# A change to a kernel

A Trainium2 kernel in raw Bass. Each change is traced through the code before it is run; then its result is given, and at the end why.

## The inputs

From the reference program:

~~~python
kernel_name = 'mk_cond_resid_d2_seqx_r2_fda650'
_drawn_inputs = setup_inputs
def setup_inputs(seed: int=0):
    np.random.seed(seed)
    _w = jnp.asarray
    def _rec_inputs():
        import jax
        import jax.numpy as jnp
        _rk = jax.random.key(seed)
        x = -0.000125 + 0.9999 * jax.random.normal(jax.random.fold_in(_rk, 1), (32, 512, 512), jnp.float32)
        _lenS = 512 - jax.random.randint(jax.random.fold_in(_rk, 7), (32,), 0, max(1, 512 // 4) + 1, jnp.int32)
        _lenS2 = 512 - jax.random.randint(jax.random.fold_in(_rk, 8), (32,), 0, max(1, 512 // 4) + 1, jnp.int32)
        cond_1024 = 0.00513981 + 1.0024 * jax.random.normal(jax.random.fold_in(_rk, 11), (32, 512), jnp.float32)
        return (x, cond_1024)
    x, cond_1024 = _rec_inputs()
    def _L0_cond_setup():
        import jax, jax.numpy as jnp
        import numpy as np
        IN_FEATURES = 512
        OUT_FEATURES = 512
        BATCH = 32
        SEQ = 512
        EPS = 1e-08
        key = jax.random.key(seed)
        k1, k2, k3 = jax.random.split(key, 3)
        Efou = jax.random.normal(k1, (BATCH, SEQ, IN_FEATURES), dtype=jnp.float32)
        y = jax.random.normal(k2, (BATCH, IN_FEATURES), dtype=jnp.float32)
        weight = jax.random.normal(k3, (IN_FEATURES, OUT_FEATURES), dtype=jnp.float32)
        return {'Efou': Efou, 'y': y, 'weight': weight}
    _L0_cond_all = _L0_cond_setup()
    _L0_cond_in = {k: v for k, v in _L0_cond_all.items() if k in ('weight',)}
    del _L0_cond_all
    def _L1_cond_setup():
        import jax, jax.numpy as jnp
        import numpy as np
        N, T, D, H = (64, 256, 512, 512)
        key = jax.random.key(seed)
        k1, k2, k3, k4 = jax.random.split(key, 4)
        x = jax.random.normal(k1, (N, T, D), dtype=jnp.float32)
        h0 = jax.random.normal(k2, (N, H), dtype=jnp.float32)
        Wx = jax.random.normal(k3, (D, H), dtype=jnp.float32) / jnp.sqrt(jnp.float32(D))
        Wh = jax.random.normal(k4, (H, H), dtype=jnp.float32) / jnp.sqrt(jnp.float32(H))
        b = jnp.zeros((H,), dtype=jnp.float32)
        return {'x': x, 'h0': h0, 'Wx': Wx, 'Wh': Wh, 'b': b}
    _L1_cond_all = _L1_cond_setup()
    _L1_cond_in = {k: v for k, v in _L1_cond_all.items() if k in ('Wx', 'Wh', 'b')}
    del _L1_cond_all
    return {'x': x, 'cond_1024': cond_1024, 'L0_cond_weight': _L0_cond_in['weight'], 'L1_cond_Wx': _L1_cond_in['Wx'], 'L1_cond_Wh': _L1_cond_in['Wh'], 'L1_cond_b': _L1_cond_in['b']}
def setup_inputs(seed=0):
    import zlib
    import numpy as np
    out = dict(_drawn_inputs(seed))
    spreads = {'L1_cond_b': (0.0, 0.1)}
    factors = {}
    for name, (base, spread) in spreads.items():
        noise = np.random.default_rng([zlib.crc32(name.encode()), seed]).standard_normal(out[name].shape)
        drawn = base * np.exp(spread * noise) if base else spread * noise
        out[name] = jnp.asarray(drawn.astype(out[name].dtype))
    for name, factor in factors.items():
        out[name] = (out[name] * factor).astype(out[name].dtype)
    return out
~~~

## The kernel

This version passes the check below. Parts that the changes do not touch are left out, as marked.

~~~python
from contextlib import ExitStack
import concourse.bass as bass
from concourse import mybir
F32 = mybir.dt.float32
F16 = mybir.dt.float16
BF16 = mybir.dt.bfloat16
I32 = mybir.dt.int32
ALU = mybir.AluOpType
ACT = mybir.ActivationFunctionType
AXIS = mybir.AxisListType
G = 32
NJ = 4
NC = 4
STEPS = 16
QT = 4
NQ = STEPS // QT
HALF = STEPS // 2
PARTS = 2
PC = NC // PARTS
PW = PC * G
NX = 3
DMA = 16
EPS = 1e-8
W_UP = 14
X1_UP = 10
XS_UP = 16.0
P_MIN, P_MAX = 2.0 ** -100, 2.0 ** 126
PAIRED = 3
H_UP = 15
WH_MIN = 2.0 ** -40
EXPONENT = 0x7F800000
def build(nc, x, cond, w0, wx, wh, bias, out):
    B, SEQ, D = x.shape
    assert B == G and D == NJ * 128 and SEQ % STEPS == 0
    NB = SEQ // STEPS
    COLS = STEPS * B
    SCALE = 1.0 / float(D) ** 0.5
# ... lines 38 to 40 left out
    def weight_rows(w):
        return w.rearrange("(j k p) n -> j p k n", j=NJ, k=NC)
    with ExitStack() as ctx:
        def sb(name, shape, dt=F32):
            return ctx.enter_context(nc.sbuf_tensor(name, shape, dt))
        def bank(name):
            return ctx.enter_context(nc.psum_tensor(name, [128, 512], F32))
        def sem(name):
            return ctx.enter_context(nc.semaphore(name))
        w0_sb = sb("w0_sb", [128, NC, D])
        w0_sq = sb("w0_sq", [128, NC, D])
        wx_sb = sb("wx_sb", [128, NC, D])
        wh_sb = sb("wh_sb", [128, NC, D])
# ... lines 54 to 72 left out
        warm = sb("warm", [128, 512], F16)
        wtop_c = sb("wtop_c", [128, 4, G])
        wtop_r = sb("wtop_r", [128, 4, G])
        wtop = sb("wtop", [128, 4], BF16)
        wheld = sb("wheld", [128, 4])
        wp = sb("wp", [128, 4])
        wup = sb("wup", [128, 4])
        xmax = sb("xmax", [128, STEPS])
        xtop_c = sb("xtop_c", [128, G])
        xtop_r = sb("xtop_r", [128, G])
        xtop = sb("xtop", [128, 1], BF16)
        xheld = sb("xheld", [128, 1])
        xp = sb("xp", [128, 1])
        x1_up = sb("x1_up", [128, 2])
        xw_down = sb("xw_down", [128, 2])
        wh_hi = sb("wh_hi", [128, PC, D], F16)
        wh_lo = sb("wh_lo", [128, PC, D], F16)
        h_hi = sb("h_hi", [128, 2, PC, B], F16)
        h_lo = sb("h_lo", [128, 2, PC, B], F16)
        z_up = sb("z_up", [128, 1])
        z_down = sb("z_down", [128, 1])
        wpz = sb("wpz", [128, 1])
        bias_s = sb("bias_s", [128, NC, G])
        x_in = sb("x_in", [128, NX, STEPS, 128])
        x_t = sb("x_t", [128, 2, NC, STEPS, B])
        xs0 = sb("xs0", [128, NC, STEPS, B])
        xs = sb("xs", [128, 2, STEPS, B])
        xs_hi = sb("xs_hi", [128, NC, COLS], F16)
        xs_lo = sb("xs_lo", [128, NC, COLS], F16)
        yd = sb("yd", [128, 2, STEPS, B])
        x1_t = sb("x1_t", [128, 2, NC, STEPS, B])
        x1_s = sb("x1_s", [128, 2, COLS])
        x1_hi = sb("x1_hi", [128, NC, COLS], F16)
        x1_lo = sb("x1_lo", [128, NC, COLS], F16)
        xwb_t = sb("xwb_t", [128, 2, COLS])
        xwb = sb("xwb", [128, 2, STEPS, 128])
        h_t = sb("h_t", [128, STEPS, NC, B])
# ... lines 110 to 113 left out
        sum_ps = bank("sum_ps")
# ... lines 115 to 137 left out
        wx_lo_done = sem("wx_lo_done")
# ... lines 139 to 145 left out
        xtop_summed = sem("xtop_summed")
# ... lines 147 to 153 left out
        x_half = [sem(f"x_half{i}") for i in range(2)]
        xs_scaled = sem("xs_scaled")
        xs_hi_done = sem("xs_hi_done")
        xs_lo_done = sem("xs_lo_done")
        y_done = sem("y_done")
        yd_done = sem("yd_done")
        x1_done = sem("x1_done")
        x1_s_done = sem("x1_s_done")
        x1_hi_done = sem("x1_hi_done")
        x1_lo_done = sem("x1_lo_done")
        xw_done = sem("xw_done")
        xwb_done = sem("xwb_done")
        xwb_turned = sem("xwb_turned")
        whtop_step = sem("whtop_step")
        z_up_step = sem("z_up_step")
        wh_scaled = sem("wh_scaled")
        wh_hi_done = sem("wh_hi_done")
        wh_lo_done = sem("wh_lo_done")
        h_hi_done = sem("h_hi_done")
        h_lo_done = sem("h_lo_done")
        z_product = sem("z_product")
        z_marked = sem("z_marked")
        z_seeded = sem("z_seeded")
        h_done = sem("h_done")
        h_turned = sem("h_turned")
        o_summed = sem("o_summed")
        x1_turned = sem("x1_turned")
        o_last_done = sem("o_last_done")
        o_stored = [sem(f"o_stored{q}") for q in range(NQ)]
        def live(m):
            return 0 <= m < NB
        WX_AT = [0, 1, 2, 4]
        LATE_AT = [6, 7, 8, 10]
        def after(eng, semaphore, count):
            if count > 0:
                eng.wait_ge(semaphore, count)
        def cols(a):
            return a.rearrange("p t b -> p (t b)")
        def loads(m):
            return (m // NX + 1 if m % NX else m // NX) * NJ * DMA
        def wait_loaded(eng, m):
            if m < 4:
                eng.wait_ge(x_loaded[m % NX], loads(m))
            else:
                eng.wait_ge(x_quarter[m % NX], ((m - 4) // NX + 1) * NQ * NJ * DMA)
        def maxed(m):
            return m if m <= 1 else 1 + NQ if m == 2 else 1 + NQ + HALF + STEPS * (m - 3)
        LATE = STEPS - QT
        def steps_of(m):
            return slice(0, STEPS) if m < NB - 1 else slice(0, LATE) if m == NB - 1 else slice(LATE, STEPS)
        def cols_of(m):
            return slice(B * steps_of(m).start, B * steps_of(m).stop)
        def size_of(m):
            return cols_of(m).stop - cols_of(m).start
        def x_block(m):
            return min(m, NB - 1)
        def h_rows(q):
            return w0_sb[:, q]
        def x1_rows(q):
            return cols(xs0[:, q])
        def wh_up(k):
            return w0_sq[:, k]
        def split_at(n, t):
            return STEPS * n + t - (STEPS * PAIRED - 1)
        block = ctx.enter_context(nc.Block())
        @block.sync
        def _(sp):
            def load(m):
                if not live(m):
                    return
                after(sp, x_turned, NQ * (m - NX + 1))
                for j in range(NJ):
                    sp.dma_start(x_in[G * j:G * j + G, m % NX],
                                 x_rows[j][:, STEPS * m:STEPS * m + STEPS, :]).then_inc(x_loaded[m % NX], DMA)
            def load_quarter(m, q, n, t):
                if not live(m):
                    return
                sp.wait_ge(h_turned, PARTS * (STEPS * n + t + 1))
                if q == 0:
                    after(sp, x_turned, NQ * (m - NX + 1))
                start = STEPS * m + QT * q
                for j in range(NJ):
                    sp.dma_start(x_in[G * j:G * j + G, m % NX, QT * q:QT * q + QT],
                                 x_rows[j][:, start:start + QT, :]).then_inc(x_quarter[m % NX], DMA)
            def store(m, q):
                if not live(m):
                    return
                sp.wait_ge(o_summed, NQ * m + q + 1)
                start = STEPS * m + QT * q
                for j in range(NJ):
                    sp.dma_start(out_rows[j][:, start:start + QT, :],
                                 o_r[G * j:G * j + G, q]).then_inc(o_stored[q], DMA)
            def load_first(half):
                at = HALF * half
                for j in range(NJ):
                    sp.dma_start(x_in[G * j:G * j + G, 0, at:at + HALF],
                                 x_rows[j][:, at:at + HALF, :]).then_inc(x_half[half], DMA)
            load_first(0)
            sp.wait_ge(bias_clear, 1)
# ... lines 253 to 261 left out
            for j in range(NJ):
                sp.dma_start(wh_sb[G * j:G * j + G], weight_rows(wh)[j]).then_inc(wh_in, DMA)
            sp.wait_ge(wx_in, NJ * DMA)
            load(2)
# ... lines 266 to 277 left out
            for j in range(NJ - 1):
                sp.dma_start(out_rows[j][:, SEQ - QT:SEQ - 1, :],
                             o_r[G * j:G * j + G, NQ - 1, 0:QT - 1]).then_inc(o_stored[NQ - 1], DMA)
            for q in range(NQ - 1):
                sp.wait_ge(o_stored[q], NJ * DMA * NB)
            sp.wait_ge(o_stored[NQ - 1], NJ * DMA * NB + DMA)
        @block.scalar
        def _(act):
            act.dma_start(cond_r[:, :], cond_rows).then_inc(cond_in, DMA)
            for j in range(NJ):
                act.dma_start(w0_sb[G * j:G * j + G], weight_rows(w0)[j]).then_inc(w0_in, DMA)
            act.wait_ge(probe_clear, 1)
            nc.scalar.activation(table_probe[:, 0:1], table_probe[:, 0:1], ACT.Sqrt).then_inc(probe_rooted, 1)
            def high_w(w, w_sb, w_hi, k, hi_done):
                if k == 0:
                    act.wait_ge(w_up_done, 1 if w == 0 else 2)
                nc.scalar.activation(w_hi[:, k], w_sb[:, k], ACT.Copy, scale=wup[:, w:w + 1]).then_inc(hi_done, 1)
            def scaled_wx(k):
                if k == 0:
                    act.wait_ge(dem_summed, 1)
                nc.scalar.activation(w0_sq[:, k], wx_sb[:, k], ACT.Copy, scale=wup[:, 2:3]).then_inc(wx_hi_done, 1)
            def tanh(n, t):
                act.wait_ge(z_product, STEPS * n + t + 1)
                if t % QT == 0:
                    after(act, o_summed, NQ * (n - 1) + t // QT + 1)
                row = 128 * (t % QT)
                for at in range(0, 128, PW):
                    if n < PAIRED:
                        nc.scalar.activation(h_rows(t // QT)[:, row + at:row + at + PW], z[t % 2][:, at:at + PW],
                                             ACT.Tanh).then_inc(h_done, 1)
                    else:
                        nc.scalar.activation(h_rows(t // QT)[:, row + at:row + at + PW], z[t % 2][:, at:at + PW],
                                             ACT.Tanh, scale=z_down[:, 0:1]).then_inc(h_done, 1)
            def h_high(n, t):
                i = split_at(n, t)
                act.wait_ge(h_turned, PARTS * (STEPS * n + t + 2))
                nc.scalar.activation(h_hi[:, i % 2], h_t[:, t, NC - PC:NC], ACT.Copy, scale=2.0 ** H_UP).then_inc(h_hi_done, 1)
            def scaled_wh(k):
                if k == 0:
                    act.wait_ge(wx_lo_done, NC)
                    act.wait_ge(z_up_step, 3)
                nc.scalar.activation(wh_up(k), wh_sb[:, k], ACT.Copy, scale=z_up[:, 0:1]).then_inc(wh_scaled, 1)
            def high_wh(k):
                act.wait_ge(w_up_done, 3)
                nc.scalar.activation(wh_hi[:, k], wh_sb[:, NC - PC + k], ACT.Copy, scale=wup[:, 3:4]).then_inc(wh_hi_done, 1)
            def xs_high(m, c):
                act.wait_ge(xs_scaled, NC * (m - 1) + c + 1)
                if c == 0:
                    act.wait_ge(y_done, NC * m)
                nc.scalar.activation(xs_hi[:, c], cols(xs[:, c % 2]), ACT.Copy).then_inc(xs_hi_done, 1)
            def x1_high(m, c):
                act.wait_ge(x1_done, NC * m + c + 1)
                if c == 0:
                    act.wait_ge(xw_done, NC * m)
                    act.wait_ge(x1_up_done, m)
                up = x1_up[:, m % 2:m % 2 + 1]
                nc.scalar.activation(x1_hi[:, c], cols(x1_t[:, m % 2, c]), ACT.Copy, scale=up).then_inc(x1_hi_done, 1)
                after(act, x1_lo_done, NC * (m - 1) + c - 1)
                nc.scalar.activation(x1_s[:, c % 2], cols(x1_t[:, m % 2, c]), ACT.Copy, scale=up).then_inc(x1_s_done, 1)
            def add_bias(m, c):
                act.wait_ge(xw_done, NC * m + c + 1)
                after(act, xwb_turned, NC * m + c - 1)
                if m == 0:
                    nc.scalar.activation(xwb_t[:, c % 2], xw_ps[c % 3][:, :], ACT.Identity,
                                         bias=bias_t[:, c, 0:1]).then_inc(xwb_done, 1)
                    return
                size, held = size_of(m), x_block(m)
                if c == 0:
                    act.wait_ge(xw_down_done, held)
                biased = bias_s if m >= PAIRED else bias_t
                nc.scalar.activation(xwb_t[:, c % 2, 0:size], xw_ps[c % 3][:, 0:size], ACT.Identity, bias=biased[:, c, 0:1],
                                     scale=xw_down[:, held % 2:held % 2 + 1]).then_inc(xwb_done, 1)
            def window(n):
                ahead, nxt = n + 2, n + 1
                for t in range(STEPS):
                    tanh(n, t)
                    if split_at(n, t) >= 0 and (n, t) != (NB - 1, STEPS - 1):
                        h_high(n, t)
                    if n == PAIRED - 1 and t < PC:
                        scaled_wh(t)
                        high_wh(t)
                    if live(nxt) and t in (1, 3, 5, 7):
                        x1_high(nxt, t // 2)
                    if n == 0 and t in WX_AT:
                        high_w(2, wx_sb, wx_hi, WX_AT.index(t), wx_hi_done)
                        scaled_wx(WX_AT.index(t))
                    if live(ahead) and t in (10, 11, 12, 13):
                        xs_high(ahead, t - 10)
                    if live(nxt) and t in (10, 11, 12, 13):
                        add_bias(nxt, t - 10)
                    if n == NB - 1 and t in LATE_AT:
                        add_bias(NB, LATE_AT.index(t))
            act.wait_ge(w0_in, NJ * DMA)
            for k in range(NC):
                nc.scalar.activation(w0_sq[:, k], w0_sb[:, k], ACT.Square).then_inc(w0_squared, 1)
            act.wait_ge(dem_step, 1)
            nc.scalar.activation(dem_0[:, :], dem_s[:, :], ACT.Sqrt).then_inc(dem_root, 1)
            act.wait_ge(probe_rooted, 1)
            nc.scalar.activation(table_probe[:, 1:2], table_probe[:, 0:1], ACT.Tanh)
            for k in range(NC):
                high_w(0, w0_sb, w0_hi, k, w0_hi_done)
            act.wait_ge(bias_done, 1)
            xs_high(1, 0)
            xs_high(1, 1)
# ... lines 382 to 387 left out
            for n in range(NB):
                window(n)
            act.wait_ge(o_summed, NQ * NB)
            j = NJ - 1
            act.dma_start(out_rows[j][:, SEQ - QT:SEQ - 1, :],
                          o_r[G * j:G * j + G, NQ - 1, 0:QT - 1]).then_inc(o_stored[NQ - 1], DMA)
            act.wait_ge(o_last_done, 1)
            act.dma_start(out_rows[:, :, SEQ - 1], o_r[:, NQ - 1, QT - 1]).then_inc(o_stored[NQ - 1], DMA)
        @block.gpsimd
        def _(pool):
            nc.gpsimd.memset(warm[:, :], 0.0).then_inc(warm_clear, 1)
            def w_low(w_hi, w_lo, k, hi_done, lo_done):
                pool.wait_ge(hi_done, 2 * k + 2)
                nc.gpsimd.tensor_tensor(w_lo[:, k], w0_sq[:, k], w_hi[:, k], ALU.subtract).then_inc(lo_done, 1)
            def sum_x1(m, c):
                pool.wait_ge(yd_done, NC * m + c + 1)
                if c == 0:
                    after(pool, x1_turned, NQ * (m - 1))
                nc.gpsimd.tensor_tensor(x1_t[:, m % 2, c], yd[:, c % 2], x_t[:, m % 2, c], ALU.add).then_inc(x1_done, 1)
            def x1_low(m, c):
                pool.wait_ge(x1_s_done, NC * (m - 1) + c + 1)
                nc.gpsimd.tensor_tensor(x1_lo[:, c], x1_s[:, c % 2], x1_hi[:, c], ALU.subtract).then_inc(x1_lo_done, 1)
            def scale_x(m, c):
                if c == 0:
                    pool.wait_ge(x_turned, NQ * m + NQ)
                    pool.wait_ge(ys_s_done, m)
                after(pool, xs_lo_done, NC * (m - 1) + c - 1)
                nc.gpsimd.tensor_tensor(xs[:, c % 2], x_t[:, m % 2, c],
                                        ys_s[:, c:c + 1, :].broadcast_to([128, STEPS, B]), ALU.mult).then_inc(xs_scaled, 1)
            def xs_low(m, c):
                pool.wait_ge(xs_hi_done, NC * (m - 1) + c + 1)
                nc.gpsimd.tensor_tensor(xs_lo[:, c], cols(xs[:, c % 2]), xs_hi[:, c], ALU.subtract).then_inc(xs_lo_done, 1)
            def sum_out(m, q):
                size = 128 * (QT - 1 if (m, q) == (NB - 1, NQ - 1) else QT)
                pool.wait_ge(h_done, PARTS * (STEPS * m + QT * q + size // 128))
                pool.wait_ge(x1_turned, NQ * m + q + 1)
                after(pool, o_stored[q], NJ * DMA * m)
                nc.gpsimd.tensor_tensor(o_r[:, q].rearrange("p t c -> p (t c)")[:, 0:size], h_rows(q)[:, 0:size],
                                        x1_rows(q)[:, 0:size], ALU.add).then_inc(o_summed, 1)
# ... lines 427 to 465 left out
        def _(dve):
            def turn_x(m, q):
                if m == 0:
                    if q % 2 == 0:
                        dve.wait_ge(x_half[q // 2], NJ * DMA)
                elif q == 0:
                    wait_loaded(dve, m)
                    after(dve, x1_done, NC * (m - 1))
                nc.vector.transpose(
                    x_t[:, m % 2, :, QT * q:QT * q + QT, :].rearrange("p c t b -> p t c b"),
                    x_in[:, m % NX, QT * q:QT * q + QT, :]).then_inc(x_turned, 1)
            def max_step(m, t):
                if t == 0:
                    wait_loaded(dve, m)
                    dve.wait_ge(xtop_folded, m - 1)
                nc.vector.tensor_reduce(xmax[:, t:t + 1], x_in[:, m % NX, t, :], AXIS.X, ALU.max,
                                        apply_absolute_value=True).then_inc(x_maxed, 1)
            def max_steps(m, t):
                if t == 0:
                    wait_loaded(dve, m)
                    dve.wait_ge(xtop_folded, m - 1)
                nc.vector.tensor_reduce(xmax[:, t:t + 2], x_in[:, m % NX, t:t + 2, :], AXIS.X, ALU.max,
                                        apply_absolute_value=True).then_inc(x_maxed, 1)
            def max_quarter(m, q):
                if q == 0:
                    wait_loaded(dve, m)
                    dve.wait_ge(xtop_folded, m - 1)
                nc.vector.tensor_reduce(xmax[:, QT * q:QT * q + QT], x_in[:, m % NX, QT * q:QT * q + QT], AXIS.X, ALU.max,
                                        apply_absolute_value=True).then_inc(x_maxed, 1)
            def max_block(m):
                wait_loaded(dve, m)
                after(dve, xtop_folded, m - 1)
                nc.vector.tensor_reduce(xmax[:, :], x_in[:, m % NX], AXIS.X, ALU.max,
                                        apply_absolute_value=True).then_inc(x_maxed, 1)
            def top_fold(m):
                dve.wait_ge(x_maxed, maxed(m))
                after(dve, xtop_spread, m - 1)
                nc.vector.tensor_reduce(xtop_c[:, 0:1], xmax[:, :], AXIS.X, ALU.max).then_inc(xtop_folded, 1)
            def top_spread(m):
                dve.wait_ge(xtop_folded, m)
                after(dve, xtop_done, m - 1)
                nc.vector.transpose(xtop_r[:, :], xtop_c[:, :]).then_inc(xtop_spread, 1)
            def top_done(m):
                dve.wait_ge(xtop_spread, m)
                after(dve, xtop_summed, m - 1)
                nc.vector.tensor_reduce(xtop[:, 0:1], xtop_r[:, :], AXIS.X, ALU.max).then_inc(xtop_done, 1)
            def top_hold(m):
                dve.wait_ge(xtop_summed, m)
                after(dve, xp_done, m - 1)
                nc.vector.tensor_scalar(xheld[:, :], sum_ps[:, 0:1], P_MIN, P_MAX, ALU.max, ALU.min).then_inc(xheld_done, 1)
            def top_power(m):
                dve.wait_ge(xheld_done, m)
                after(dve, x1_up_done, m - 1)
                after(dve, dem_b_done, m - 1)
                after(dve, xw_down_done, m - 1)
                nc.vector.tensor_scalar(xp[:, :].bitcast(I32), xheld[:, :].bitcast(I32), EXPONENT, None,
                                        ALU.bitwise_and).then_inc(xp_done, 1)
            def x1_up_of(m):
                dve.wait_ge(xp_done, m)
                after(dve, x1_s_done, NC * (m - 2))
                nc.vector.tensor_scalar(x1_up[:, m % 2:m % 2 + 1].bitcast(I32), xp[:, :].bitcast(I32), -1.0,
                                        float((254 + X1_UP) << 23), ALU.mult, ALU.add).then_inc(x1_up_done, 1)
            def top_wh(k):
                if k == 0:
                    dve.wait_ge(wh_in, NJ * DMA)
                nc.vector.tensor_reduce(wtop_c[:, 3, k:k + 1], wh_sb[:, k], AXIS.X, ALU.max,
                                        apply_absolute_value=True).then_inc(whtop_step, 1)
            def z_ups():
                dve.wait_ge(w_up_done, 3)
                nc.vector.tensor_scalar(z_up[:, :], wup[:, 3:4], 2.0 ** H_UP, None, ALU.mult).then_inc(z_up_step, 1)
                nc.vector.tensor_scalar(z_down[:, :], wp[:, 3:4], 2.0 ** -(W_UP + H_UP), None, ALU.mult).then_inc(z_up_step, 1)
                dve.wait_ge(z_up_step, 2)
                nc.vector.tensor_scalar(wpz[:, :], wp[:, 2:3], z_up[:, 0:1], None, ALU.mult).then_inc(z_up_step, 1)
                nc.vector.tensor_scalar(bias_s[:, :, :].rearrange("p c b -> p (c b)"),
                                        bias_t[:, :, :].rearrange("p c b -> p (c b)"), z_up[:, 0:1], None,
                                        ALU.mult).then_inc(z_up_step, 1)
            def low_wh(k):
                dve.wait_ge(wh_hi_done, k + 1)
                nc.vector.scalar_tensor_tensor(wh_lo[:, k], wh_sb[:, NC - PC + k], wup[:, 3:4], wh_hi[:, k],
                                               ALU.mult, ALU.subtract).then_inc(wh_lo_done, 1)
            def h_low(n, t):
                i = split_at(n, t)
                dve.wait_ge(h_hi_done, i + 1)
                nc.vector.scalar_tensor_tensor(h_lo[:, i % 2], h_t[:, t, NC - PC:NC], 2.0 ** H_UP, h_hi[:, i % 2],
                                               ALU.mult, ALU.subtract).then_inc(h_lo_done, 1)
            def xw_down_of(m):
                if m == 1:
                    dve.wait_ge(wxtop_step, 5)
                after(dve, xwb_done, NC * (m - 1))
                if m == PAIRED:
                    dve.wait_ge(z_up_step, 4)
                by = wpz[:, 0:1] if m >= PAIRED else wp[:, 2:3]
                nc.vector.tensor_scalar(xw_down[:, m % 2:m % 2 + 1], xp[:, :], by, 2.0 ** -(W_UP + X1_UP),
                                        ALU.mult, ALU.mult).then_inc(xw_down_done, 1)
            def ys_scale(m):
                dve.wait_ge(x1_up_done, m)
                after(dve, xs_scaled, NC * (m - 1))
                nc.vector.tensor_scalar(ys_s[:, :, :].rearrange("p c b -> p (c b)"),
                                        ys_n[:, :, :].rearrange("p c b -> p (c b)"),
                                        x1_up[:, m % 2:m % 2 + 1], XS_UP, ALU.mult, ALU.mult).then_inc(ys_s_done, 1)
            def dem_scale(m):
                after(dve, yd_done, NC * m)
                nc.vector.tensor_scalar(dem_b[:, :, :].rearrange("p c b -> p (c b)"),
                                        dem_n[:, :, :].rearrange("p c b -> p (c b)"),
                                        xp[:, :], 2.0 * 2.0 ** -W_UP / (XS_UP * 2.0 ** X1_UP),
                                        ALU.mult, ALU.mult).then_inc(dem_b_done, 1)
            def scale_y(m, c):
                dve.wait_ge(y_done, NC * m + c + 1)
                after(dve, x1_done, NC * m + c - 1)
                by, ps = dem, xw_ps[c - 1] if c >= 2 else y_ps[c]
                if m > 0:
                    by, ps = dem_b, y_ps[c % 2]
                    dve.wait_ge(dem_b_done, m)
                nc.vector.tensor_tensor(yd[:, c % 2], ps[:, :].rearrange("p (t b) -> p t b", b=B),
                                        by[:, c:c + 1, :].broadcast_to([128, STEPS, B]), ALU.mult).then_inc(yd_done, 1)
            def turn_xwb(m, c):
                dve.wait_ge(xwb_done, NC * m + c + 1)
                nc.vector.transpose(xwb[:, x_block(m) % 2, steps_of(m), G * c:G * c + G],
                                    xwb_t[:, c % 2, 0:size_of(m)].rearrange("p (t b) -> p t b", b=B)).then_inc(xwb_turned, 1)
            def turn_x1(m, q):
                dve.wait_ge(x1_done, NC * m + NC)
                after(dve, o_summed, NQ * (m - 1) + q + 1)
                nc.vector.transpose(x1_rows(q).rearrange("p (t c) -> p t c", t=QT),
                                    x1_t[:, m % 2, :, QT * q:QT * q + QT, :].rearrange("p c t b -> p t c b")
                                    ).then_inc(x1_turned, 1)
            def seed(n, t):
                if t == 0:
                    dve.wait_ge(xwb_turned, NC * n + NC)
                if n == NB - 1 and t == LATE:
                    dve.wait_ge(xwb_turned, NC * NB + NC)
                if STEPS * n + t < 2:
                    dve.wait_ge(z_marked, 2)
                else:
                    dve.wait_ge(h_done, PARTS * (STEPS * n + t - 1))
                nc.vector.tensor_copy(z[t % 2][:, 0:128], xwb[:, n % 2, t]).then_inc(z_seeded, 1)
            def window(n):
                far, ahead, nxt = n + 3, n + 2, n + 1
                for t in range(STEPS):
                    if t < STEPS - 1:
                        seed(n, t + 1)
                    elif live(nxt):
                        seed(nxt, 0)
                    if 0 < n < PAIRED:
                        max_step(far, t)
                    if n == 0 and t >= HALF:
                        max_steps(far, 2 * (t - HALF))
                    if n == NB - 1 and t == STEPS - 1:
                        break
                    for part in range(PARTS):
                        dve.wait_ge(h_done, PARTS * (STEPS * n + t) + part + 1)
                        row = 128 * (t % QT) + PW * part
                        nc.vector.transpose(h_t[:, t, PC * part:PC * part + PC].rearrange("p c b -> p (c b)"),
                                            h_rows(t // QT)[:, row:row + PW]).then_inc(h_turned, 1)
                    if n >= PAIRED and live(far):
                        max_step(far, t)
                    if split_at(n, t) >= 0:
                        h_low(n, t)
                    if live(nxt) and t in (0, 2, 4, 6):
                        scale_y(nxt, t // 2)
                    if live(ahead) and t in (1, 3, 5, 7):
                        turn_x(ahead, t // 2)
                    if n == 0 and t == 1:
                        turn_x1(0, 0)
                    if t in (8, 9, 10):
                        turn_x1(n, t - 7)
                    if t == 15 and live(nxt):
                        turn_x1(nxt, 0)
                    if live(nxt) and t in (11, 12, 13, 14):
# ... lines 634 to 658 left out
                    if live(far) and t == 15:
                        top_fold(far)
                    if n == 0 and 9 <= t < 9 + NC:
                        top_wh(t - 9)
                    if n == 0 and t == 13:
                        top_turn(3, 4, whtop_step, NC)
                    if n == 0 and t == 14:
                        top_groups(3, 4, whtop_step, NC + 1)
                    if n == 1 and t == 5:
                        w_held(3, 4, whtop_step, 3, WH_MIN)
                        w_power(3, 4, whtop_step, NC + 3)
                    if n == 1 and t == 6:
                        w_up(3, 4, whtop_step, NC + 4)
                    if n == 1 and t == 7:
                        z_ups()
                    if n == PAIRED - 1 and t in (4, 5):
                        low_wh(t - 4)
            nc.vector.memset(bias_r[:, :], 0.0).then_inc(bias_clear, 1)
            nc.vector.memset(table_probe[:, :], 0.0).then_inc(probe_clear, 1)
            nc.vector.memset(wtop_c[:, :, :], 0.0).then_inc(tops_clear, 1)
            nc.vector.memset(xtop_c[:, :], 0.0).then_inc(tops_clear, 1)
            nc.vector.memset(ones[:, :], 1.0).then_inc(tops_clear, 1)
            dve.wait_ge(cond_in, DMA)
            h_start = h_t[:, STEPS - 1].rearrange("p c b -> p (c b)")
            nc.vector.transpose(h_start, cond_r[:, :]).then_inc(h_turned, PARTS)
            dve.wait_ge(h_turned, PARTS)
            ys_flat = ys[:, :, :].rearrange("p c b -> p (c b)")
            nc.vector.tensor_scalar(ys_flat, h_start, SCALE, None, ALU.mult).then_inc(ys_done, 1)
            dve.wait_ge(ys_done, 1)
            nc.vector.tensor_tensor(ys2[:, :, :], ys[:, :, :], ys[:, :, :], ALU.mult).then_inc(ys_done, 1)
            dve.wait_ge(tops_clear, 3)
            nc.vector.tensor_reduce(wtop_c[:, 1, 0:1], ys_flat, AXIS.X, ALU.max, apply_absolute_value=True).then_inc(wtop_step, 1)
            def scale_x0(half, c):
                if c == 0:
                    dve.wait_ge(x_turned, 2 * half + 2)
                at = HALF * half
                nc.vector.tensor_tensor(xs0[:, c, at:at + HALF], x_t[:, 0, c, at:at + HALF],
                                        ys[:, c:c + 1, :].broadcast_to([128, HALF, B]),
                                        ALU.mult).then_inc(xs0_done, 1)
            def top_w0(k):
                if k == 0:
                    dve.wait_ge(w0_in, NJ * DMA)
                nc.vector.tensor_reduce(wtop_c[:, 0, k:k + 1], w0_sb[:, k], AXIS.X, ALU.max,
                                        apply_absolute_value=True).then_inc(wtop_step, 1)
            def top_wx():
                dve.wait_ge(wx_in, NJ * DMA)
                nc.vector.tensor_reduce(wtop_c[:, 2, 0:1], wx_sb[:, :, :], AXIS.XY, ALU.max,
                                        apply_absolute_value=True).then_inc(wxtop_step, 1)
            def top_turn(a, b, step, count):
                dve.wait_ge(step, count)
                nc.vector.transpose(wtop_r[:, a:b].rearrange("p w g -> p (w g)"),
                                    wtop_c[:, a:b].rearrange("p w g -> p (w g)")).then_inc(step, 1)
            def top_groups(a, b, step, count):
                dve.wait_ge(step, count)
                nc.vector.tensor_reduce(wtop[:, a:b], wtop_r[:, a:b], AXIS.X, ALU.max).then_inc(step, 1)
            def w_held(a, b, step, summed, least=P_MIN):
                dve.wait_ge(wtop_summed, summed)
                nc.vector.tensor_scalar(wheld[:, a:b], sum_ps[:, a:b], least, P_MAX, ALU.max, ALU.min).then_inc(step, 1)
            def w_power(a, b, step, count):
                dve.wait_ge(step, count)
                nc.vector.tensor_scalar(wp[:, a:b].bitcast(I32), wheld[:, a:b].bitcast(I32), EXPONENT, None,
                                        ALU.bitwise_and).then_inc(step, 1)
            def w_up(a, b, step, count):
                dve.wait_ge(step, count)
                nc.vector.tensor_scalar(wup[:, a:b].bitcast(I32), wp[:, a:b].bitcast(I32), -1.0,
                                        float((254 + W_UP) << 23), ALU.mult, ALU.add).then_inc(w_up_done, 1)
            def low_w0(k):
                dve.wait_ge(w0_hi_done, k + 1)
                nc.vector.scalar_tensor_tensor(w0_lo[:, k], w0_sb[:, k], wup[:, 0:1], w0_hi[:, k],
                                               ALU.mult, ALU.subtract).then_inc(w0_lo_done, 1)
            def dem_mult(out, a, b, count):
                dve.wait_ge(dem_step, count)
                nc.vector.tensor_tensor(out[:, :], a[:, :], b[:, :], ALU.mult).then_inc(dem_step, 1)
            turn_x(0, 0)
            turn_x(0, 1)
# ... lines 734 to 741 left out
            dve.wait_ge(dem_summed, 1)
            nc.vector.tensor_scalar(dem_s[:, :], sum_ps[:, 0:128], EPS, None, ALU.add).then_inc(dem_step, 1)
            top_turn(0, 2, wtop_step, 1 + NC)
            top_groups(0, 2, wtop_step, 2 + NC)
# ... lines 746 to 751 left out
            dve.wait_ge(dem_step, 4)
            nc.vector.tensor_scalar(dem_q[:, :], dem_q[:, :], -0.5, 1.5, ALU.mult, ALU.add).then_inc(dem_step, 1)
            dem_mult(dem_q, dem_0, dem_q, 5)
            w_held(0, 2, wtop_step, 1)
# ... lines 756 to 760 left out
            nc.vector.tensor_scalar(dem_n[:, :, :].rearrange("p c b -> p (c b)"),
                                    dem[:, :, :].rearrange("p c b -> p (c b)"), wp[:, 0:1], wp[:, 1:2],
                                    ALU.mult, ALU.mult).then_inc(dem_step, 1)
            dve.wait_ge(w_up_done, 1)
            nc.vector.tensor_scalar(ys_n[:, :, :].rearrange("p c b -> p (c b)"), ys_flat, wup[:, 1:2],
# ... lines 766 to 803 left out
            for n in range(NB):
                window(n)
            dve.wait_ge(h_done, PARTS * STEPS * NB)
            dve.wait_ge(o_stored[NQ - 1], NJ * DMA * (NB - 1))
            last = 128 * (QT - 1)
# ... lines 809 to 811 left out
        def _(pe):
            def tile(ps, w, a, c, k, first, last):
                for j in range(NJ):
                    at = 128 * j + G * c
                    mm = nc.tensor.matmul(ps[G * j:G * j + G, :], w[:, k, at:at + G], a, start=first, stop=last)
                return mm
            def y_chunk(m, c):
                ps = y_ps[c % 2]
                after(pe, yd_done, NC * m + c - 1)
                for k in range(NC):
# ... lines 822 to 832 left out
                    if k < NC - 1:
                        yield
                mm.then_inc(y_done, 1)
                yield
            def first_y(half, c, k):
                ps, at = xw_ps[c - 1] if c >= 2 else y_ps[c], HALF * half
                pe.wait_ge(xs0_done, NC * half + k + 1)
                mm = tile(ps[:, at * B:(at + HALF) * B], w0_sb, cols(xs0[:, k, at:at + HALF]), c, k,
                          k == 0, k == NC - 1)
                if half == 1 and k == NC - 1:
                    mm.then_inc(y_done, 1)
            XW_PARTS = [(0, 0), (0, 1), (1, 0), (1, 1), (0, 2), (1, 2), (2, 0), (2, 1), (0, 3), (1, 3), (2, 2), (2, 3),
                        (3, 0), (3, 1), (3, 2), (3, 3)]
            XW_FREE = {0: 0, 1: -2, 2: -1, 3: 1}
            def xw_chunks(m):
                for c, k in XW_PARTS:
# ... lines 849 to 851 left out
                    if m == 0:
# ... lines 853 to 859 left out
                        if k == NC - 1:
                            mm.then_inc(xw_done, 1)
                        yield
                        continue
                    if c == 0:
                        pe.wait_ge(x1_hi_done, NC * (x_block(m) - 1) + k + 1)
                        if m == 1:
                            pe.wait_ge(wx_lo_done, k + 1)
                    tile(ps, wx_lo, x1_hi[:, k, at], c, k, k == 0, False)
                    yield
                    tile(ps, wx_hi, x1_hi[:, k, at], c, k, False, False)
                    yield
                    if c == 0:
                        pe.wait_ge(x1_lo_done, NC * (x_block(m) - 1) + k + 1)
                    mm = tile(ps, wx_hi, x1_lo[:, k, at], c, k, False, k == NC - 1)
                    if k == NC - 1:
                        mm.then_inc(xw_done, 1)
                    yield
            def step_product(bank, h, w, last):
                for j in range(NJ):
                    mm = nc.tensor.matmul(bank[G * j:G * j + G, 0:128], h, w[:, 128 * j:128 * j + 128], start=False,
                                          stop=last, skip_group_check=True)
                return mm
            def chain(n, t):
                if n == PAIRED and t == 0:
                    pe.wait_ge(wh_scaled, PC)
                pe.wait_ge(z_seeded, STEPS * n + t + 1)
                if n == 0 and t == 0:
                    pe.wait_ge(wh_in, NJ * DMA)
                for k in range(NC if n < PAIRED else PC):
                    if k % PC == 0:
                        pe.wait_ge(h_turned, PARTS * (STEPS * n + t) + k // PC + 1)
                    wh = wh_sb[:, k] if n < PAIRED else wh_up(k)
                    mm = step_product(z[t % 2], h_t[:, (t - 1) % STEPS, k], wh, k == NC - 1)
                if n >= PAIRED:
                    i = split_at(n, t - 1)
                    if i == 0:
                        pe.wait_ge(wh_lo_done, PC)
                    pe.wait_ge(h_hi_done, i + 1)
                    for k in range(PC):
                        step_product(z[t % 2], h_hi[:, i % 2, k], wh_hi[:, k], False)
                        step_product(z[t % 2], h_hi[:, i % 2, k], wh_lo[:, k], False)
                    pe.wait_ge(h_lo_done, i + 1)
                    for k in range(PC):
                        mm = step_product(z[t % 2], h_lo[:, i % 2, k], wh_hi[:, k], k == PC - 1)
                mm.then_inc(z_product, 1)
            def top_sum(m):
                pe.wait_ge(xtop_done, m)
                if m == 1:
                    pe.wait_ge(wtop_step, 4 + NC)
                if m == 2:
                    pe.wait_ge(wxtop_step, 4)
                if m == 4:
                    pe.wait_ge(whtop_step, NC + 3)
                after(pe, xheld_done, m - 1)
                for j in range(NJ):
                    mm = nc.tensor.matmul(sum_ps[G * j:G * j + G, 0:1], ones[:, :], xtop[:, :], start=True, stop=True)
                mm.then_inc(xtop_summed, 1)
            PASSES = 6
            LATE_PASSES = 5
            WARM = 3
            def keep_warm(count):
                for _ in range(count):
                    tile(y_ps[0], w0_hi, xs_hi[:, 0], 0, 0, True, True)
            def fill(n):
                ahead, nxt = n + 2, n + 1
                if live(nxt):
                    for c in range(1, NC):
                        yield from y_chunk(nxt, c)
                    yield from xw_chunks(nxt)
                if live(ahead):
                    yield from y_chunk(ahead, 0)
                if n == NB - 1:
                    yield from xw_chunks(NB)
# ... lines 934 to 949 left out
            def w_sum(a, b, step, count):
                pe.wait_ge(step, count)
                for j in range(NJ):
                    mm = nc.tensor.matmul(sum_ps[G * j:G * j + G, a:b], ones[:, :], wtop[:, a:b], start=True, stop=True)
                mm.then_inc(wtop_summed, 1)
            def dem_products():
                for k in range(NC):
                    pe.wait_ge(w0_squared, k + 1)
                    for j in range(NJ):
                        mm = nc.tensor.matmul(sum_ps[G * j:G * j + G, 0:128], ys2[:, k],
                                              w0_sq[:, k, 128 * j:128 * j + 128], start=(k == 0), stop=(k == NC - 1))
                mm.then_inc(dem_summed, 1)
            pe.wait_ge(warm_clear, 1)
            pe.wait_ge(tops_clear, 3)
# ... lines 964 to 974 left out
            for i in range(2):
                for j in range(NJ):
                    mm = nc.tensor.matmul(z[i][G * j:G * j + G, 0:128], ys2[:, 0], w0_sq[:, 0, 128 * j:128 * j + 128],
                                          start=True, stop=True)
                mm.then_inc(z_marked, 1)
            pe.wait_ge(dem_step, 1)
            w_sum(0, 2, wtop_step, 3 + NC)
# ... lines 982 to 996 left out
_INS = ['x', 'cond_1024', 'L0_cond_weight', 'L1_cond_Wx', 'L1_cond_Wh', 'L1_cond_b']
_OUTS = [((32, 512, 512), 'float32')]
def kernel(**inputs):
# ... lines 1000 to 1005 left out
    for name in _INS:
        a = _np.ascontiguousarray(inputs[name])
        arrays[f"in_{name}_dram"] = a
        args.append(nc.dram_tensor(f"in_{name}_dram", a.shape, _mybir.dt.from_np(a.dtype), kind="ExternalInput").ap())
    for i, (shape, dtype) in enumerate(_OUTS):
        dt = _mybir.dt.from_np(_np.dtype(dtype))
        args.append(nc.dram_tensor(f"out_{i}_dram", shape, dt, kind="ExternalOutput").ap())
# ... lines 1013 to 1016 left out
~~~

## The check

Each version is built for the chip and then run in the instruction-level simulator with its race detector on. The run must end, and the outputs must be finite and agree with the reference within bounds. A version can fail by a data race, a semaphore race, a deadlock, NaN or inf, wrong values, a read of memory that it has not written, or a refusal by the build. The simulator fills memory that was never written with NaN and refuses most reads of bytes that still belong to an earlier tile.

## Change 1, to the kernel above

~~~diff
--- before.py
+++ after.py
@@ -85,10 +85,10 @@
         xp = sb("xp", [128, 1])
         x1_up = sb("x1_up", [128, 2])
         xw_down = sb("xw_down", [128, 2])
-        wh_hi = sb("wh_hi", [128, PC, D], F16)
-        wh_lo = sb("wh_lo", [128, PC, D], F16)
-        h_hi = sb("h_hi", [128, 2, PC, B], F16)
-        h_lo = sb("h_lo", [128, 2, PC, B], F16)
+        wh_hi = sb("wh_hi", [128, NC, D], F16)
+        wh_lo = sb("wh_lo", [128, NC, D], F16)
+        h_hi = sb("h_hi", [128, 2, PARTS, PW], F16)
+        h_lo = sb("h_lo", [128, 2, PARTS, PW], F16)
         z_up = sb("z_up", [128, 1])
         z_down = sb("z_down", [128, 1])
         wpz = sb("wpz", [128, 1])
@@ -166,7 +166,6 @@
         xwb_turned = sem("xwb_turned")
         whtop_step = sem("whtop_step")
         z_up_step = sem("z_up_step")
-        wh_scaled = sem("wh_scaled")
         wh_hi_done = sem("wh_hi_done")
         wh_lo_done = sem("wh_lo_done")
         h_hi_done = sem("h_hi_done")
@@ -211,8 +210,9 @@
             return w0_sb[:, q]
         def x1_rows(q):
             return cols(xs0[:, q])
-        def wh_up(k):
-            return w0_sq[:, k]
+        def h_part(t, part):
+            ps = z[t % 2] if part else sum_ps
+            return ps[:, 256:256 + PW]
         def split_at(n, t):
             return STEPS * n + t - (STEPS * PAIRED - 1)
         block = ctx.enter_context(nc.Block())
@@ -310,16 +310,13 @@
                                              ACT.Tanh, scale=z_down[:, 0:1]).then_inc(h_done, 1)
             def h_high(n, t):
                 i = split_at(n, t)
-                act.wait_ge(h_turned, PARTS * (STEPS * n + t + 2))
-                nc.scalar.activation(h_hi[:, i % 2], h_t[:, t, NC - PC:NC], ACT.Copy, scale=2.0 ** H_UP).then_inc(h_hi_done, 1)
-            def scaled_wh(k):
-                if k == 0:
-                    act.wait_ge(wx_lo_done, NC)
-                    act.wait_ge(z_up_step, 3)
-                nc.scalar.activation(wh_up(k), wh_sb[:, k], ACT.Copy, scale=z_up[:, 0:1]).then_inc(wh_scaled, 1)
+                for part in range(PARTS):
+                    act.wait_ge(h_turned, PARTS * (STEPS * n + t + 1) + part + 1)
+                    nc.scalar.activation(h_hi[:, i % 2, part], h_part(t, part), ACT.Copy,
+                                         scale=2.0 ** H_UP).then_inc(h_hi_done, 1)
             def high_wh(k):
                 act.wait_ge(w_up_done, 3)
-                nc.scalar.activation(wh_hi[:, k], wh_sb[:, NC - PC + k], ACT.Copy, scale=wup[:, 3:4]).then_inc(wh_hi_done, 1)
+                nc.scalar.activation(wh_hi[:, k], wh_sb[:, k], ACT.Copy, scale=wup[:, 3:4]).then_inc(wh_hi_done, 1)
             def xs_high(m, c):
                 act.wait_ge(xs_scaled, NC * (m - 1) + c + 1)
                 if c == 0:
@@ -353,8 +350,7 @@
                     tanh(n, t)
                     if split_at(n, t) >= 0 and (n, t) != (NB - 1, STEPS - 1):
                         h_high(n, t)
-                    if n == PAIRED - 1 and t < PC:
-                        scaled_wh(t)
+                    if n == PAIRED - 1 and t < NC:
                         high_wh(t)
                     if live(nxt) and t in (1, 3, 5, 7):
                         x1_high(nxt, t // 2)
@@ -541,13 +537,14 @@
                                         ALU.mult).then_inc(z_up_step, 1)
             def low_wh(k):
                 dve.wait_ge(wh_hi_done, k + 1)
-                nc.vector.scalar_tensor_tensor(wh_lo[:, k], wh_sb[:, NC - PC + k], wup[:, 3:4], wh_hi[:, k],
+                nc.vector.scalar_tensor_tensor(wh_lo[:, k], wh_sb[:, k], wup[:, 3:4], wh_hi[:, k],
                                                ALU.mult, ALU.subtract).then_inc(wh_lo_done, 1)
             def h_low(n, t):
                 i = split_at(n, t)
-                dve.wait_ge(h_hi_done, i + 1)
-                nc.vector.scalar_tensor_tensor(h_lo[:, i % 2], h_t[:, t, NC - PC:NC], 2.0 ** H_UP, h_hi[:, i % 2],
-                                               ALU.mult, ALU.subtract).then_inc(h_lo_done, 1)
+                for part in range(PARTS):
+                    dve.wait_ge(h_hi_done, PARTS * i + part + 1)
+                    nc.vector.scalar_tensor_tensor(h_lo[:, i % 2, part], h_part(t, part), 2.0 ** H_UP, h_hi[:, i % 2, part],
+                                                   ALU.mult, ALU.subtract).then_inc(h_lo_done, 1)
             def xw_down_of(m):
                 if m == 1:
                     dve.wait_ge(wxtop_step, 5)
@@ -614,8 +611,12 @@
                     for part in range(PARTS):
                         dve.wait_ge(h_done, PARTS * (STEPS * n + t) + part + 1)
                         row = 128 * (t % QT) + PW * part
-                        nc.vector.transpose(h_t[:, t, PC * part:PC * part + PC].rearrange("p c b -> p (c b)"),
-                                            h_rows(t // QT)[:, row:row + PW]).then_inc(h_turned, 1)
+                        turned = h_t[:, t, PC * part:PC * part + PC].rearrange("p c b -> p (c b)")
+                        if split_at(n, t) >= 0:
+                            turned = h_part(t, part)
+                            if t == 2 and part == 0 and live(n + 2):
+                                dve.wait_ge(xtop_summed, n + 2)
+                        nc.vector.transpose(turned, h_rows(t // QT)[:, row:row + PW]).then_inc(h_turned, 1)
                     if n >= PAIRED and live(far):
                         max_step(far, t)
                     if split_at(n, t) >= 0:
@@ -671,7 +672,7 @@
                         w_up(3, 4, whtop_step, NC + 4)
                     if n == 1 and t == 7:
                         z_ups()
-                    if n == PAIRED - 1 and t in (4, 5):
+                    if n == PAIRED - 1 and 4 <= t < 4 + NC:
                         low_wh(t - 4)
             nc.vector.memset(bias_r[:, :], 0.0).then_inc(bias_clear, 1)
             nc.vector.memset(table_probe[:, :], 0.0).then_inc(probe_clear, 1)
@@ -881,27 +882,29 @@
                                           stop=last, skip_group_check=True)
                 return mm
             def chain(n, t):
-                if n == PAIRED and t == 0:
-                    pe.wait_ge(wh_scaled, PC)
                 pe.wait_ge(z_seeded, STEPS * n + t + 1)
                 if n == 0 and t == 0:
                     pe.wait_ge(wh_in, NJ * DMA)
-                for k in range(NC if n < PAIRED else PC):
-                    if k % PC == 0:
-                        pe.wait_ge(h_turned, PARTS * (STEPS * n + t) + k // PC + 1)
-                    wh = wh_sb[:, k] if n < PAIRED else wh_up(k)
-                    mm = step_product(z[t % 2], h_t[:, (t - 1) % STEPS, k], wh, k == NC - 1)
-                if n >= PAIRED:
+                if n < PAIRED:
+                    for k in range(NC):
+                        if k % PC == 0:
+                            pe.wait_ge(h_turned, PARTS * (STEPS * n + t) + k // PC + 1)
+                        mm = step_product(z[t % 2], h_t[:, (t - 1) % STEPS, k], wh_sb[:, k], k == NC - 1)
+                else:
                     i = split_at(n, t - 1)
                     if i == 0:
-                        pe.wait_ge(wh_lo_done, PC)
-                    pe.wait_ge(h_hi_done, i + 1)
-                    for k in range(PC):
-                        step_product(z[t % 2], h_hi[:, i % 2, k], wh_hi[:, k], False)
-                        step_product(z[t % 2], h_hi[:, i % 2, k], wh_lo[:, k], False)
-                    pe.wait_ge(h_lo_done, i + 1)
-                    for k in range(PC):
-                        mm = step_product(z[t % 2], h_lo[:, i % 2, k], wh_hi[:, k], k == PC - 1)
+                        pe.wait_ge(wh_lo_done, NC)
+                    for k in range(NC):
+                        part, at = k // PC, G * (k % PC)
+                        if k % PC == 0:
+                            pe.wait_ge(h_hi_done, PARTS * i + part + 1)
+                        step_product(z[t % 2], h_hi[:, i % 2, part, at:at + G], wh_hi[:, k], False)
+                        step_product(z[t % 2], h_hi[:, i % 2, part, at:at + G], wh_lo[:, k], False)
+                    for k in range(NC):
+                        part, at = k // PC, G * (k % PC)
+                        if k % PC == 0:
+                            pe.wait_ge(h_lo_done, PARTS * i + part + 1)
+                        mm = step_product(z[t % 2], h_lo[:, i % 2, part, at:at + G], wh_hi[:, k], k == NC - 1)
                 mm.then_inc(z_product, 1)
             def top_sum(m):
                 pe.wait_ge(xtop_done, m)
~~~

### Trace

1. The diff, in order.
 - `wh_hi`, `wh_lo` grow from 2 to 4 chunks. `h_hi`, `h_lo` become `[128, 2, 2, 64]` F16.
 - Semaphore `wh_scaled` is removed. `wh_up` (on `w0_sq`) is replaced by `h_part`: PSUM columns 256:320 of `sum_ps` (part 0) or `z[t % 2]` (part 1).
 - ACT: `h_high` makes two activations from `h_part`; `scaled_wh` goes; `high_wh` runs for four k.
 - DVE: `low_wh` runs for four k; `h_low` makes two operations; from `split_at >= 0` the transposes go to `h_part`, with a new wait on `xtop_summed` at t == 2.
 - PE: `chain` for n >= 3 uses only fp16 pieces, in 48 `step_product` calls.

2. Space. `wh_hi` and `wh_lo` add 2 KiB each per partition, `h_hi` and `h_lo` 256 bytes each, so growth is 4.5 KiB. The printed large buffers come to about 161 KiB with the change. The unprinted fp16 weight pairs and `o_r` would add about 24 KiB, and small tiles several more. That stays well below 208 KiB. `h_part` adds no bank; 320 columns fit in 512.

3. Are the operands legal? The transpose is F32, 4 bytes, 128 x 64 on both sides, made of 32 x 32 blocks, and the vector engine may write 4-byte data to PSUM. `h_low` has one PSUM tensor input and one SBUF tensor input; the Trainium skill's PSUM page restricts only a second PSUM tensor. ACT reads F32 PSUM. The matmul operands are `[128, 32]` and `[128, 128]`, both F16.

4. Semaphore counts. The initial transpose gives `h_turned` 2. Step s, part p brings it to 2(s+1)+p+1, equal to the `h_high` wait. At (2,15), s=47, i=0: values 97 and 98. `h_hi_done` reaches 2i+p+1: 1, 2 for i=0; 3, 4 for i=1. `h_low` waits for the same. `h_lo_done` follows the same rule, and `chain(3,0)` with `split_at(3,-1)` = 0 waits for 1 and 2. A middle trip, (4,0): s=63 is its predecessor, i=16, waits 33 and 34. The last turned step is (15,14); (15,15) breaks in DVE and is excluded in ACT.

5. Does any reader still need `h_t` after step 47? `chain` for n >= 3 takes only `h_hi`/`h_lo`; `sum_out` takes `h_rows`. `chain(2,15)` reads `h_t[:, 14]`, still written because `split_at(2,14)` is -1. The printed readers are served.

6. The removed ACT waits: `wx_lo_done >= 4` and `z_up_step >= 3`. `tanh` for n >= 3 reads `z_down`, written by DVE in `z_ups`. Is that write still ordered before it? `add_bias(3, 0)`, in window 2 at t=10, waits for `xw_down_done >= 3`. `xw_down_of(3)` had `dve.wait_ge(z_up_step, 4)` before that increment, so `z_down` is finished before `tanh(3,0)`. `w0_sq` is no longer overwritten, so the `wx_lo_done` protection has nothing left to protect. `high_wh` keeps its `w_up_done` wait of 3.

7. Weight pieces. ACT writes `wh_hi` k=0..3 at window 2, t=0..3. DVE `low_wh` at t=4..7 waits for k+1. PE waits `wh_lo_done >= 4` at i=0, which covers both arrays. `wh_sb` was loaded before DVE could form its maximum, from which `w_up_done` 3 derives.

8. `sum_ps` between ACT and DVE. DVE writes part 0 at step t. ACT reads it after `h_turned`. DVE `h_low` part 0 reads it after `h_hi_done`, when ACT has moved to part 1 in the z bank. Can DVE's part 1 transpose collide with ACT's part 0 read? No: it writes z, not `sum_ps`. The next part 0 transpose comes after `h_low(t)` waited for both ACT reads.

9. The z bank. Part 1 is written after `h_done` counts both tanh halves, so ACT no longer reads columns 0:128 of `z[t % 2]`. PE's `chain(t)` finished before tanh. PE's `chain(t+1)` uses the other bank. Could seed(t+2) collide with ACT's `h_high(t)` part 1? The seed is issued in iteration t+1, after `h_low(t)` part 1, which waited for that read. `chain(t+2)` waits for `z_seeded`. Seed(t+1), issued before the transposes of t, is likewise behind `h_low(t-1)`.

10. DVE read after write: `h_low` reads what the transpose wrote. Its `h_hi_done` wait descends from the transpose's own `h_turned`, so completion is established rather than assumed from issue order.

11. `sum_ps` against PE. `top_sum(m)` writes column 0 of the bank now holding part 0, and the collision rule goes by bank and quadrant, so disjoint columns do not help. In window n the sum is for m = n+2: `top_fold(far)` at t=15 of window n-1 supplies it. PE needs `xtop_done` m, from DVE's `top_done`; its place is in omitted lines. If it follows `h_low(n,1)` in iteration 1, both ACT reads of step 1 are complete before PE can start. The part 0 transpose of step 2 then waits for `xtop_summed >= n+2`, hence for PE's write. `top_hold` shares DVE's queue with the transposes. In window 2 the only affected step is t=15, and `xs_high(4)` at t=10 already required sum 4 through `ys_s_done`.

12. Can that new wait deadlock? `chain(n,3)` needs step 2's transpose, so PE must issue `top_sum` before `chain(n,3)`, and DVE must issue `top_done` before the t=2 transpose. Both places are in omitted lines and are not guessed at. For n = 14 and 15 `live(n + 2)` is false, so no wait for a sum that never comes.

13. `first_mm` of `top_sum` clears bits of the bank but not data, and part 0 is never accumulated. Columns 0:128 of z keep bits set by `z_marked`, and every `step_product` has `start=False`, so seeds are added to.

14. Buffer reuse. `h_hi[:, i % 2]` is rewritten two steps later, after `tanh` waited for `z_product` of a chain later than its last reader. `h_lo` inherits this through `h_hi_done`.

15. Values. h times 2^15 is at most 32768, inside fp16. Seeds carry `z_up` = wup * 2^15, matching both factors, and `z_down` undoes it. The three products hi*hi, hi*lo and lo*hi omit only lo*lo, about 2^-22 relative; this is the scheme already used for half the chunks.

16. Weighing. No printed line yields a certain fault. The riskiest new access is the part 0 transpose into `sum_ps` beside `top_sum`; `dve.wait_ge(xtop_summed, n + 2)` closes it, provided the omitted placement is at step 1. A misplacement would appear as a bank conflict or a deadlock. The forecast is a pass.

Verdict before the run: it passes the check (chance of passing: 77 in 100).

### Result

The version passed the check. It also gave the right result on a Trainium2 chip.

## Why change 1 passed

A near version failed with a data race:

~~~text
PsumBankConflict: PSUM bank conflict (core 0): DVE WRITE(z1) and the earlier Activation READ(z1) both use PSUM bank 1, partitions 0-31, and nothing orders them: the earlier instruction is Activation instruction #180 and engine DVE is only synchronized with Activation instructions through #179.
Prior Instruction I-1650 : ACT Activation out=[dt.float32@w0_sb_set+1984:[[2048, 128], [1, 64]]] in=[dt.float32@z1_set+64:[[512, 128], [1, 64]], 0, 1, 0] func=ActivationFunctionType.Tanh  update:S[h_done]++1
Current Instruction I-8458 : DVE StreamTranspose wait:S[h_done]>=95 out=[dt.float32@z1_set+256:[[512, 128], [1, 64]]] in=[dt.float32@w0_sb_set+1920:[[2048, 128], [1, 64]]]  update:S[h_turned]++1
~~~

From that version to this one:

~~~diff
--- before.py
+++ after.py
@@ -212,5 +212,6 @@
             return cols(xs0[:, q])
         def h_part(t, part):
-            return z[t % 2][:, 256 + PW * part:256 + PW * part + PW]
+            ps = z[t % 2] if part else sum_ps
+            return ps[:, 256:256 + PW]
         def split_at(n, t):
             return STEPS * n + t - (STEPS * PAIRED - 1)
@@ -614,4 +615,6 @@
                         if split_at(n, t) >= 0:
                             turned = h_part(t, part)
+                            if t == 2 and part == 0 and live(n + 2):
+                                dve.wait_ge(xtop_summed, n + 2)
                         nc.vector.transpose(turned, h_rows(t // QT)[:, row:row + PW]).then_inc(h_turned, 1)
                     if n >= PAIRED and live(far):
~~~

The easiest place to break is the part 0 transpose. DVE issues it after only the first half of tanh: the wait is `PARTS * (STEPS * n + t) + part + 1`. ACT may still be reading columns 64:128 of `z[t % 2]` at that point.

The near version put part 0 into that same bank. Its message shows step (2, 15). The DVE transpose waits for `h_done` >= 95 = 2·47 + 1 and writes `z1` at column 256. ACT's second tanh, I-1650, reads `z1` from column 64, and its increment would make 96. The columns are disjoint, but the bank is the same. The PSUM page and the message both treat that as a conflict.

In this version `ps = z[t % 2] if part else sum_ps` sends part 0 to another bank. Part 1 may use the z bank because its wait is 96, after both tanh reads.

The move makes `sum_ps` shared with `top_sum`, which PE writes for block n + 2. `dve.wait_ge(xtop_summed, n + 2)` before the part 0 transpose of t == 2 orders that write before the new contents. On the earlier side, `h_low` waits for both ACT copies before DVE goes on, so a `top_done` issued later releases PE only after those reads. The call that places `top_done` is left out. No run shows the new bank without the added wait.

The trace in hindsight. The forecast was right. Steps 8, 9 and 11 decided it: the banks of part 0 and part 1, the `h_done` count of part 1, and the wait before t == 2. No step says that the part 0 transpose waits for the first tanh half alone, which is why part 0 needs another bank.

False steps:
- Step 1, "in 48 `step_product` calls": there are 12 calls (8 + 4), which make 48 matmuls.
- Step 4, "The last turned step is (15,14)": `NB` = 512 / 16 = 32, so it is (31, 14), and DVE breaks at (31, 15).
- Step 12, "For n = 14 and 15": `live(n + 2)` is false for n = 30 and 31.

Steps 11 and 12 rested on the left-out places of `top_done` and `top_sum`. The simulator pass settles for the checker that they neither conflict nor deadlock. Step 2 estimated unprinted buffers, and the build settles the space. The correct chip run is separate evidence for the values.

To carry over. When a change moves intermediate data into spare columns of a PSUM bank, list every other engine's access to that bank, disjoint columns included, and check by semaphore count that each one is ordered, down to the half of a split operation that the wait does not cover.
